# Steady loop unrolled from two to four pairs per trip, with the per-step work of the scalar and vector engines rearranged and the drain steps rebalanced

A Trainium2 kernel in raw Bass, reviewed for correctness before it was run.

## The reference

~~~python
import numpy as np
import jax
import jax.numpy as jnp
def _softmax(x, axis=-1):
    return jax.nn.softmax(x, axis=axis)
def _gelu(x):
    return jax.nn.gelu(x, approximate=True)
def _silu(x):
    return jax.nn.silu(x)
def _sigmoid(x):
    return jax.nn.sigmoid(x)
def _layernorm(x, axis=-1, eps=1e-05):
    m = jnp.mean(x, axis=axis, keepdims=True)
    v = jnp.var(x, axis=axis, keepdims=True)
    return (x - m) / jnp.sqrt(v + eps)
def _scatter_add(tgt, idx, src, axis=0):
    return tgt.at[idx].add(src)
def _segment_sum(src, seg, n):
    return jax.ops.segment_sum(src, seg, n)
kernel_name = 'mk_adj_resnorm_d2_adj_r2_251bb5'
def setup_inputs(seed: int=0):
    np.random.seed(seed)
    _w = jnp.asarray
    def _rec_inputs():
        import jax
        import jax.numpy as jnp
        _gk = jax.random.key(seed)
        x = -0.0003929 + 0.9999 * jax.random.normal(jax.random.fold_in(_gk, 1), (64, 128, 256), jnp.float32)
        _a = jax.random.bernoulli(jax.random.fold_in(_gk, 2), 0.03125, (64, 128, 128))
        _a = jnp.logical_or(_a, jnp.eye(128, dtype=bool))
        _af = _a.astype(jnp.float32)
        _af = _af * jax.random.uniform(jax.random.fold_in(_gk, 3), (64, 128, 128), jnp.float32, 0.05, 1)
        adj = _af
        return (x, adj)
    x, adj = _rec_inputs()
    def _L0_gnn_setup():
        import jax, jax.numpy as jnp
        import numpy as np
        EPS = 1e-06
        key = jax.random.key(seed)
        k1, k2, k3 = jax.random.split(key, 3)
        B, N, F, O = (8, 2048, 256, 256)
        x = jax.random.normal(k1, (B, N, F), dtype=jnp.float32)
        adj = jax.random.uniform(k2, (B, N, N), dtype=jnp.float32)
        W = jax.random.normal(k3, (O, 2 * F), dtype=jnp.float32) * (1.0 / np.sqrt(2 * F))
        return {'x': x, 'adj': adj, 'W': W}
    _L0_gnn_all = _L0_gnn_setup()
    _L0_gnn_in = {k: v for k, v in _L0_gnn_all.items() if k in ('W',)}
    del _L0_gnn_all
    def _L1_gnn_setup():
        import jax, jax.numpy as jnp
        import numpy as np
        EPS_LN = 1e-05
        def hypergraph_conv(x, adj, W, b):
            N, C, _ = adj.shape
            H = (adj != 0).astype(x.dtype)
            w = adj.reshape(N, -1)[:, :C]
            xw = jnp.einsum('ncd,hd->nch', x, W)
            Dn = jnp.einsum('nce,ne->nc', H, w)
            Dn = jnp.where(Dn > 0, 1.0 / Dn, 0.0)
            Be = H.sum(axis=1)
            Be = jnp.where(Be > 0, 1.0 / Be, 0.0)
            m = Be[:, :, None] * jnp.einsum('nce,nch->neh', H, xw)
            out = Dn[:, :, None] * jnp.einsum('nce,neh->nch', H, m)
            return out + b
        def layer_norm(x, g, b):
            mu = jnp.mean(x, axis=-1, keepdims=True)
            var = jnp.var(x, axis=-1, keepdims=True)
            return (x - mu) * jax.lax.rsqrt(var + EPS_LN) * g + b
        key = jax.random.key(seed)
        ks = jax.random.split(key, 4)
        N, C, Din, Dh, Dout = (16, 512, 256, 512, 256)
        x = jax.random.normal(ks[0], (N, C, Din), dtype=jnp.float32)
        adj = jax.random.uniform(ks[1], (N, C, C), dtype=jnp.float32, minval=0.1, maxval=1.0)
        W1 = jax.random.normal(ks[2], (Dh, Din), dtype=jnp.float32) * (1.0 / np.sqrt(Din))
        b1 = jnp.zeros((Dh,), dtype=jnp.float32)
        gamma = jnp.ones((Dh,), dtype=jnp.float32)
        beta = jnp.zeros((Dh,), dtype=jnp.float32)
        W2 = jax.random.normal(ks[3], (Dout, Dh), dtype=jnp.float32) * (1.0 / np.sqrt(Dh))
        b2 = jnp.zeros((Dout,), dtype=jnp.float32)
        return {'x': x, 'adj': adj, 'W1': W1, 'b1': b1, 'gamma': gamma, 'beta': beta, 'W2': W2, 'b2': b2}
    _L1_gnn_all = _L1_gnn_setup()
    _L1_gnn_in = {k: v for k, v in _L1_gnn_all.items() if k in ('W1', 'b1', 'gamma', 'beta', 'W2', 'b2')}
    del _L1_gnn_all
    return {'x': x, 'adj': adj, 'L0_gnn_W': _L0_gnn_in['W'], 'L1_gnn_W1': _L1_gnn_in['W1'], 'L1_gnn_b1': _L1_gnn_in['b1'], 'L1_gnn_gamma': _L1_gnn_in['gamma'], 'L1_gnn_beta': _L1_gnn_in['beta'], 'L1_gnn_W2': _L1_gnn_in['W2'], 'L1_gnn_b2': _L1_gnn_in['b2']}
def reference(x, adj, L0_gnn_W, L1_gnn_W1, L1_gnn_b1, L1_gnn_gamma, L1_gnn_beta, L1_gnn_W2, L1_gnn_b2):
    import jax
    import jax.numpy as jnp
    def _L0_gnn_ref(x, adj, W):
        import jax, jax.numpy as jnp
        import numpy as np
        EPS = 1e-06
        deg = jnp.sum(adj, axis=-1, keepdims=True)
        agg = jnp.einsum('bij,bjf->bif', adj, x) / jnp.maximum(deg, EPS)
        cat = jnp.concatenate([x, agg], axis=2)
        out = jnp.einsum('bnf,of->bno', cat, W)
        return jax.nn.relu(out)
    def _L1_gnn_ref(x, adj, W1, b1, gamma, beta, W2, b2):
        import jax, jax.numpy as jnp
        import numpy as np
        EPS_LN = 1e-05
        def hypergraph_conv(x, adj, W, b):
            N, C, _ = adj.shape
            H = (adj != 0).astype(x.dtype)
            w = adj.reshape(N, -1)[:, :C]
            xw = jnp.einsum('ncd,hd->nch', x, W)
            Dn = jnp.einsum('nce,ne->nc', H, w)
            Dn = jnp.where(Dn > 0, 1.0 / Dn, 0.0)
            Be = H.sum(axis=1)
            Be = jnp.where(Be > 0, 1.0 / Be, 0.0)
            m = Be[:, :, None] * jnp.einsum('nce,nch->neh', H, xw)
            out = Dn[:, :, None] * jnp.einsum('nce,neh->nch', H, m)
            return out + b
        def layer_norm(x, g, b):
            mu = jnp.mean(x, axis=-1, keepdims=True)
            var = jnp.var(x, axis=-1, keepdims=True)
            return (x - mu) * jax.lax.rsqrt(var + EPS_LN) * g + b
        h = jax.nn.relu(hypergraph_conv(x, adj, W1, b1))
        h = layer_norm(h, gamma, beta)
        y = hypergraph_conv(h, adj, W2, b2)
        return y + x
    x = _layernorm(x + _L0_gnn_ref(x, adj, L0_gnn_W), axis=-1)
    x = _layernorm(x + _L1_gnn_ref(x, adj, L1_gnn_W1, L1_gnn_b1, L1_gnn_gamma, L1_gnn_beta, L1_gnn_W2, L1_gnn_b2), axis=-1)
    return x
_drawn_inputs = setup_inputs
def setup_inputs(seed=0):
    import zlib
    import numpy as np
    out = dict(_drawn_inputs(seed))
    spreads = {'L1_gnn_b1': (0.0, 0.1),
     'L1_gnn_gamma': (1.0, 0.2),
     'L1_gnn_beta': (0.0, 0.1),
     'L1_gnn_b2': (0.0, 0.1)}
    factors = {}
    for name, (base, spread) in spreads.items():
        noise = np.random.default_rng([zlib.crc32(name.encode()), seed]).standard_normal(out[name].shape)
        drawn = base * np.exp(spread * noise) if base else spread * noise
        out[name] = jnp.asarray(drawn.astype(out[name].dtype))
    for name, factor in factors.items():
        out[name] = (out[name] * factor).astype(out[name].dtype)
    return out
~~~

## The kernel before

This version passed the check below.

Parts that the change does not touch are left out, as marked.

~~~python
import concourse.bass as bass
from concourse import mybir
from contextlib import ExitStack
def gnn_hypergraph_kernel(nc: bass.Bass, x: bass.AP, adj: bass.AP, gnn_w: bass.AP, w1: bass.AP,
                          b1: bass.AP, gamma: bass.AP, beta: bass.AP, w2: bass.AP, b2: bass.AP,
                          out: bass.AP):
    fp32 = mybir.dt.float32
    fp32r = mybir.dt.float32r
    bf16 = mybir.dt.bfloat16
    ALU = mybir.AluOpType
    ACT = mybir.ActivationFunctionType
    AX = mybir.AxisListType
    GRAPHS, P, D = x.shape
    HID = w1.shape[0]
    KD = D // P
    KH = HID // P
    PAIRS = GRAPHS // 2
    EPS_DEG = 1e-6
    EPS_LN = 1e-5
    TINY = 1.17549435e-38
    STAT = D + 2
    x_d = x.rearrange("(n g) p d -> n p g d", g=2)
# ... lines 23 to 25 left out
    with ctx:
        def sb(name, shape, dt=fp32):
            return ctx.enter_context(nc.sbuf_tensor(name, shape, dt))
        def sem(name):
            return ctx.enter_context(nc.semaphore(name))
# ... lines 31 to 78 left out
        x1_b2 = sb("x1_b2", [P, 2, 2, D])
        u_t = [sb(f"u_t_{part}", [P, KD, 2, P], fp32r) for part in ("high", "low")]
        h = sb("h", [P, KH, 2, P])
        h_split = [sb(f"h_{part}", [P, KH, 2, P], fp32r) for part in ("high", "low")]
# ... lines 83 to 88 left out
        veps_h = sb("veps_h", [P, 2])
        rstd_h = sb("rstd_h", [P, 2])
        q_sb = sb("q_sb", [P, 2, D])
        q_split = [sb(f"q_{part}", [P, 2, D], fp32r) for part in ("high", "low")]
        pre2 = sb("pre2", [P, 2, 2, D])
        stats2 = sb("stats2", [P, 2, 6])
        mv2 = sb("mv2", [P, 2, 2])
        veps2 = sb("veps2", [P, 2])
        rstd2 = sb("rstd2", [P, 2, 2])
        shift2 = sb("shift2", [P, 2, 2])
        out_sb = sb("out_sb", [P, 2, 2, D])
        bank = [ctx.enter_context(nc.psum_tensor(f"bank{i}", [P, 512], fp32)) for i in range(8)]
        ps_adj_t = bank[0][:, 0:2 * P]
# ... lines 102 to 105 left out
        ps_y = [bank[3], bank[4]]
        ps_u_t = bank[5]
        ps_f = [bank[3][:, D:2 * D], bank[4][:, D:2 * D]]
        ps_z = [bank[6], bank[7]]
        ps_z_last = [bank[0], bank[2]]
        ps_q = [bank[6], bank[7]]
        s_w_in = [sem(f"w{i}_in") for i in range(3)]
        s_vectors_in = sem("vectors_in")
# ... lines 114 to 124 left out
        s_centred = sem("w2_centred")
        s_x_in = [sem(f"x_in{i}") for i in range(2)]
        s_adj_in = [sem(f"adj_in{i}") for i in range(2)]
        s_stored = [sem(f"stored{i}") for i in range(2)]
        s_sums = sem("sums_ready")
        s_safe = sem("safe_ready")
# ... lines 131 to 159 left out
        s_x1_b2 = sem("x1_b2_ready")
        s_u_ps = sem("u_in_psum")
        s_u_hi = sem("u_t_high_ready")
        s_u_t = sem("u_t_ready")
        s_z_ps = sem("z_in_psum")
# ... lines 165 to 173 left out
        s_var_h = sem("var_h_ready")
        s_veps_h = sem("veps_h_ready")
        s_rstd_h = sem("rstd_h_ready")
        s_q = sem("q_ready")
        s_q_hi = sem("q_high_ready")
        s_q_lo = sem("q_low_ready")
        s_f_ps = sem("f_in_psum")
        s_pre2 = sem("pre2_ready")
        s_stats2 = sem("stats2_ready")
        s_mv2 = sem("mv2_ready")
        s_veps2 = sem("veps2_ready")
        s_rstd2 = sem("rstd2_ready")
        s_shift2 = sem("shift2_ready")
        s_out = sem("out_ready")
        CONSTS = 10
        HIGH, LOW = 0, 1
        PASSES = ((HIGH, HIGH), (HIGH, LOW), (LOW, HIGH))
        H_ORDER = [[(HIGH, 0), (HIGH, 1), (LOW, 0), (LOW, 1)], [(HIGH, 2), (HIGH, 3)], [(LOW, 2), (LOW, 3)]]
        def nth(i, c, per=1, k=0):
            return 2 * per * i + (per * c + k + 1)
        def loads(i, c):
            return 16 * i + 16 * (c // 2 + 1)
        def run(eng, step):
            for t in range(4):
                step(0, t)
            with eng.Fori(2, PAIRS // 2 - 2) as i:
                step(i, 0)
                step(i, 1)
            for t in range(PAIRS - 4, PAIRS + 3):
                step(0, t)
        def is_step(i, c, t):
            return isinstance(i, int) and c == t
        def live(i, c):
            return not isinstance(i, int) or 0 <= c < PAIRS
        def is_drain(i, c):
            return isinstance(i, int) and c >= PAIRS
        def splits_q(i, c):
            return live(i, c) and not is_drain(i, c + 2)
        def is_last(i, c):
            return is_step(i, c, PAIRS - 1)
        def z_banks(i, c):
            return ps_z_last if is_last(i, c) else ps_z
        def later(i, c, least):
            return not isinstance(i, int) or c >= least
        def sum_squares(ops, eng, i, c):
            for b in range(2):
                eng.wait_ge(s_h_sq, nth(i, c, 2, b))
                ops.tensor_tensor(h_sq2[:, b], h_sq[:, 2 * b], h_sq[:, 2 * b + 1], ALU.add).then_inc(s_h_sq2, 1)
            eng.wait_ge(s_h_sq2, nth(i, c, 2, 1))
            ops.tensor_tensor(h_sq1[:, :], h_sq2[:, 0], h_sq2[:, 1], ALU.add).then_inc(s_h_sq1, 1)
        block = ctx.enter_context(nc.Block())
        @block.sync
        def _(sp):
            def load_adj(i, c):
                slot = c % 2
                if later(i, c, 2):
                    sp.wait_ge(s_prep, nth(i, c - 2, 2, 1))
                    sp.wait_ge(s_adj_n, nth(i, c - 2, 2, 1))
                sp.dma_start(adj_sb[:, slot], adj_d[2 * i + c]).then_inc(s_adj_in[slot], 16)
                for g in range(2):
                    row = adj_d[2 * i + c, 0:1, g, :].to_broadcast([P, P])
                    sp.dma_start(hub_sb[:, slot, g], row).then_inc(s_adj_in[slot], 16)
            def load_x(i, c):
                slot = c % 2
                if later(i, c, 2):
                    sp.wait_ge(s_pre1, nth(i, c - 2, 2, 1))
                sp.dma_start(x_sb[:, slot], x_d[2 * i + c]).then_inc(s_x_in[slot], 16)
            load_x(0, 0)
            sp.dma_start(w0_raw[:, :, :], gnn_w.rearrange("(b p) f -> p b f", p=P)).then_inc(s_w_in[0], 16)
            load_adj(0, 0)
            sp.dma_start(w1_raw[:, :, :], w1.rearrange("(b p) f -> p b f", p=P)).then_inc(s_w_in[1], 16)
            load_x(0, 1)
            load_adj(0, 1)
            with nc.allow_non_contiguous_dma(reason="three vectors of 512, once"):
                for col, vec in ((b1_col, b1), (gamma_col, gamma), (beta_col, beta)):
                    sp.dma_start(col[:, :], vec.rearrange("(k p) -> p k", p=P)).then_inc(s_vectors_in, 16)
            sp.dma_start(b2_rows[:, :], b2.rearrange("(a d) -> a d", a=1).to_broadcast([P, D])).then_inc(s_vectors_in, 16)
            sp.dma_start(w2_raw[:, :, :], w2.rearrange("(b p) f -> p b f", p=P)).then_inc(s_w_in[2], 16)
            load_adj(0, 2)
            def step(i, c):
                if live(i, c + 3):
                    load_adj(i, c + 3)
                if live(i, c + 2):
                    load_x(i, c + 2)
                if live(i, c - 3):
                    sp.wait_ge(s_out, nth(i, c - 3, 2, 1))
                    sp.dma_start(out_d[2 * i + (c - 3)], out_sb[:, (c - 3) % 2]).then_inc(s_stored[(c - 3) % 2], 16)
            run(sp, step)
            for slot in range(2):
                sp.wait_ge(s_stored[slot], 16 * (PAIRS // 2))
        @block.gpsimd
        def _(pool):
            nc.gpsimd.memset(ident[:, :], 0.0).then_inc(s_consts, 1)
            nc.gpsimd.memset(ident_ones[:, 0:P], 0.0).then_inc(s_consts, 1)
            nc.gpsimd.memset(ones_col[:, :], 1.0).then_inc(s_consts, 1)
            nc.gpsimd.memset(ident_ones[:, P:P + 2], 1.0).then_inc(s_consts, 1)
            nc.gpsimd.memset(minus_half[:, :], -0.5).then_inc(s_consts, 1)
            nc.gpsimd.memset(floors[:, 0:2], EPS_DEG).then_inc(s_consts, 1)
            nc.gpsimd.memset(floors[:, 2:4], TINY).then_inc(s_consts, 1)
            nc.gpsimd.memset(w2g[:, :, D:D + 2], 1.0).then_inc(s_consts, 1)
            pool.wait_ge(s_consts, 8)
            for m in (ident, ident_ones):
                nc.gpsimd.affine_select(out=m[:, 0:P], in_=m[:, 0:P], compare_op=ALU.not_equal, fill=1.0,
                                        base=0, pattern=[[-1, P]], channel_multiplier=1).then_inc(s_consts, 1)
            pool.wait_ge(s_consts, CONSTS)
# ... lines 279 to 281 left out
            def low_part(low, full, high, s_low):
                nc.gpsimd.tensor_tensor(low, full, high.bitcast(fp32), ALU.subtract).then_inc(s_low, 1)
            def widen(wide, col):
                nc.gpsimd.tensor_copy(wide[:, :, :], col[:, :].unsqueeze(2).to_broadcast([P, KH, P])).then_inc(s_wide, 1)
            def step(i, c):
                if live(i, c):
                    pool.wait_ge(s_adj_hi, nth(i, c))
                    slot = c % 2
                    low_part(adj_t_split[LOW][:, slot], adj_t[:, :], adj_t_split[HIGH][:, slot], s_adj_lo)
                if is_step(i, c, 0):
                    widen(gamma_wide, gamma_col)
                if live(i, c - 2):
                    inverse_root(i, c - 2, rstd_h[:, :], veps_h, s_veps_h, s_rstd_h)
                if splits_q(i, c - 2):
                    if later(i, c - 2, 1):
                        pool.wait_ge(s_f_ps, nth(i, c - 3, 2, 1))
                    for g in range(2):
                        pool.wait_ge(s_q_hi, nth(i, c - 2, 2, g))
                        low_part(q_split[LOW][:, g], q_sb[:, g], q_split[HIGH][:, g], s_q_lo)
                if is_step(i, c, 1):
                    pool.wait_ge(s_w_hi[2], 1)
                    low_part(w2c[LOW][:, :], w2g[:, :], w2c[HIGH][:, :], s_w_lo[2])
                if live(i, c - 3):
                    inverse_root(i, c - 3, rstd2[:, (c - 3) % 2], veps2, s_veps2, s_rstd2)
                if splits_q(i, c - 1):
                    pool.wait_ge(s_g_hi, nth(i, c - 1))
                    slot = (c - 1) % 2
                    low_part(g_split[LOW][:, slot], g_sb[:, slot], g_split[HIGH][:, slot], s_g_lo)
                if live(i, c):
                    inverse_root(i, c, rstd1[:, :], veps1, s_veps1, s_rstd1)
                if live(i, c - 1) and not is_last(i, c - 1):
                    sum_squares(nc.gpsimd, pool, i, c - 1)
                if live(i, c):
# ... lines 315 to 317 left out
                    if later(i, c, 2):
                        pool.wait_ge(s_pre2, nth(i, c - 2, 2, 1))
                    for g in range(2):
                        nc.gpsimd.tensor_tensor(x1_b2[:, c % 2, g], x1[:, g], b2_half[:, :], ALU.add)\
                            .then_inc(s_x1_b2, 1)
            pool.wait_ge(s_vectors_in, 16 * 4)
            widen(beta_wide, beta_col)
            run(pool, step)
        @block.scalar
        def _(act):
            def copy_adj_t(i, c):
                act.wait_ge(s_adj_ps, nth(i, c))
                if later(i, c, 1):
                    act.wait_ge(s_adj_lo, nth(i, c - 1))
                nc.scalar.activation(adj_t[:, :], ps_adj_t, ACT.Copy).then_inc(s_adj_t, 1)
                nc.scalar.activation(adj_t_split[HIGH][:, c % 2], ps_adj_t, ACT.Copy).then_inc(s_adj_hi, 1)
                nc.scalar.activation(edges_dn_t[:, :], ps_edn_t, ACT.Copy).then_inc(s_edn_t, 1)
            def scale_adj(i, c):
                act.wait_ge(s_recips, nth(i, c))
                for g in range(2):
                    nc.scalar.activation(adj_n[:, g], adj_sb[:, c % 2, g], ACT.Copy, scale=recips[:, g:g + 1])\
                        .then_inc(s_adj_n, 1)
            def scale_edges(i, c):
                act.wait_ge(s_be, nth(i, c))
                for g in range(2):
                    nc.scalar.activation(edges_be_t[:, g], ps_edges_t[:, g, 0:P], ACT.Copy, scale=be[:, g:g + 1])\
                        .then_inc(s_ebe_t, 1)
            def relu_h(i, c, b):
                act.wait_ge(s_z_ps, nth(i, c, KH, 2 * b + 1))
                for m in (2 * b, 2 * b + 1):
                    nc.scalar.activation(h[:, m], z_banks(i, c)[b][:, (m % 2) * 2 * P:(m % 2 + 1) * 2 * P],
                                         ACT.Relu, bias=b1_col[:, m:m + 1]).then_inc(s_h, 1)
                act.wait_ge(s_h, nth(i, c, KH, 2 * b + 1))
                part = slice(2 * b, 2 * b + 2)
                nc.scalar.activation(h_split[HIGH][:, part], h[:, part], ACT.Copy).then_inc(s_h_hi, 1)
            def square_h(b):
                part = slice(2 * b, 2 * b + 2)
                nc.scalar.activation(h_sq[:, part], h[:, part], ACT.Square).then_inc(s_h_sq, 1)
            def copy_w2():
                for j in range(2):
                    act.wait_ge(s_w_ps[2], j + 1)
                    nc.scalar.activation(w2t[:, 2 * j:2 * j + 2], bank[6 + j][:, :], ACT.Copy).then_inc(s_w2t, 1)
            def scale_w2():
                act.wait_ge(s_w2t, 2)
                for k in range(KH):
                    nc.scalar.activation(w2g[:, k, 0:D], w2t[:, k, :], ACT.Copy, scale=gamma_col[:, k:k + 1])\
                        .then_inc(s_w2g, 1)
            def copy_x_t(i, c):
                act.wait_ge(s_x_ps, nth(i, c))
                nc.scalar.activation(x_t[HIGH][:, :], ps_x_t[:, :], ACT.Copy).then_inc(s_x_hi, 1)
            def high_parts(n, parts, banks):
                for k in range(KD):
                    act.wait_ge(s_w_ps[n], k + 1)
                    nc.scalar.activation(parts[HIGH][:, k], banks[k][:, :], ACT.Copy).then_inc(s_w_hi[n], 1)
            def step(i, c):
                if live(i, c - 1):
                    act.wait_ge(s_u_ps, nth(i, c - 1))
                    nc.scalar.activation(u_t[HIGH][:, :], ps_u_t[:, :], ACT.Copy).then_inc(s_u_hi, 1)
                if splits_q(i, c - 1):
                    if later(i, c - 1, 2):
                        act.wait_ge(s_f_ps, nth(i, c - 3, 2, 1))
                    slot = (c - 1) % 2
                    nc.scalar.activation(g_split[HIGH][:, slot], g_sb[:, slot], ACT.Copy).then_inc(s_g_hi, 1)
                if live(i, c):
                    for g in range(2):
                        act.wait_ge(s_y_ps, nth(i, c, 2, g))
                        nc.scalar.activation(yb[HIGH][:, g], ps_y[g][:, D:2 * D], ACT.Copy).then_inc(s_yb_hi, 1)
                if is_step(i, c, 0):
                    copy_adj_t(0, 0)
                    scale_edges(0, 0)
                    copy_w2()
                if is_step(i, c, 1):
                    act.wait_ge(s_centred, 1)
                    nc.scalar.activation(w2c[HIGH][:, :], w2g[:, :], ACT.Copy).then_inc(s_w_hi[2], 1)
                if splits_q(i, c - 2):
                    if later(i, c - 2, 1):
                        act.wait_ge(s_f_ps, nth(i, c - 3, 2, 1))
                    for g in range(2):
                        act.wait_ge(s_q, nth(i, c - 2, 2, g))
                        nc.scalar.activation(q_split[HIGH][:, g], q_sb[:, g], ACT.Copy).then_inc(s_q_hi, 1)
                if live(i, c):
                    act.wait_ge(s_g_ps, nth(i, c))
                    nc.scalar.activation(g_sb[:, c % 2], ps_g, ACT.Copy).then_inc(s_g, 1)
                if live(i, c + 1):
                    copy_x_t(i, c + 1)
                    scale_adj(i, c + 1)
                if is_step(i, c, 0):
                    scale_w2()
                if live(i, c - 1):
                    relu_h(i, c - 1, 0)
                    relu_h(i, c - 1, 1)
                    square_h(0)
                    square_h(1)
                if live(i, c + 1):
                    copy_adj_t(i, c + 1)
                    scale_edges(i, c + 1)
                if live(i, c - 3):
                    act.wait_ge(s_shift2, nth(i, c - 3))
                    if later(i, c - 3, 2):
                        act.wait_ge(s_stored[(c - 3) % 2], loads(i, c - 5))
                    for g in range(2):
                        nc.scalar.activation(out_sb[:, (c - 3) % 2, g], pre2[:, (c - 3) % 2, g], ACT.Identity,
                                             bias=shift2[:, (c - 3) % 2, g:g + 1],
                                             scale=rstd2[:, (c - 3) % 2, g:g + 1]).then_inc(s_out, 1)
            copy_x_t(0, 0)
            high_parts(0, wab, ps_y)
            scale_adj(0, 0)
            high_parts(1, w1t, ps_z)
            act.wait_ge(s_vectors_in, 16 * 4)
            run(act, step)
        @block.vector
        def _(dve):
            def low_part(parts, full, s_high, s_low, value):
                dve.wait_ge(s_high, value)
                nc.vector.tensor_tensor(parts[LOW][:, :], full, parts[HIGH][:, :].bitcast(fp32), ALU.subtract)\
                    .then_inc(s_low, 1)
            def low_parts(n, parts, banks):
                for k in range(KD):
                    dve.wait_ge(s_w_hi[n], k + 1)
                    nc.vector.tensor_tensor(parts[LOW][:, k], banks[k][:, :], parts[HIGH][:, k].bitcast(fp32),
                                            ALU.subtract).then_inc(s_w_lo[n], 1)
            def centre_w2():
                dve.wait_ge(s_beta_ps, 1)
                nc.vector.tensor_copy(beta_w2[:, :], bank[7][:, 0:D]).then_inc(s_beta_w2, 1)
                dve.wait_ge(s_sum_ps, 1)
                dve.wait_ge(s_w2g, KH)
                nc.vector.scalar_tensor_tensor(
                    out=w2g[:, :, 0:D], in0=bank[6][:, 0:D].unsqueeze(1).to_broadcast([P, KH, D]), scalar=-1.0 / HID,
                    in1=w2g[:, :, 0:D], op0=ALU.mult, op1=ALU.add).then_inc(s_centred, 1)
            def sum_adj(i, c):
                slot = c % 2
                a = adj_sb[:, slot]
                dve.wait_ge(s_adj_in[slot], 3 * loads(i, c))
                nc.vector.tensor_reduce(sums[:, 0:2], a, AX.X, ALU.add).then_inc(s_sums, 1)
                for g in range(2):
                    nc.vector.scalar_tensor_tensor(
                        out=picked[:, g], in0=adj_sb[:, slot, g], scalar=0.0, in1=hub_sb[:, slot, g],
                        op0=ALU.not_equal, op1=ALU.mult, accum_out=sums[:, 2 + g:3 + g]).then_inc(s_sums, 1)
                if later(i, c, 1):
                    dve.wait_ge(s_adj_ps, nth(i, c - 1))
                nc.vector.tensor_scalar(edges[:, :], a, 0.0, None, ALU.not_equal).then_inc(s_prep, 1)
            def invert_sums(i, c):
                dve.wait_ge(s_sums, nth(i, c, 3, 2))
                nc.vector.tensor_tensor(safe[:, :], sums[:, :], floors[:, :], ALU.max).then_inc(s_safe, 1)
                dve.wait_ge(s_safe, nth(i, c))
                if later(i, c, 1):
                    dve.wait_ge(s_adj_n, nth(i, c - 1, 2, 1))
                nc.vector.reciprocal(recips[:, :], safe[:, :]).then_inc(s_recips, 1)
            def scale_edges(i, c):
                dve.wait_ge(s_recips, nth(i, c))
                nc.vector.scalar_tensor_tensor(out=dn[:, :], in0=sums[:, 2:4], scalar=0.0, in1=recips[:, 2:4],
                                               op0=ALU.is_gt, op1=ALU.mult).then_inc(s_dn, 1)
                dve.wait_ge(s_dn, nth(i, c))
                nc.vector.tensor_tensor(edges_dn[:, :], edges[:, :], dn[:, :].unsqueeze(2).to_broadcast([P, 2, P]),
                                        ALU.mult).then_inc(s_prep, 1)
            def invert_counts(i, c):
                dve.wait_ge(s_adj_ps, nth(i, c))
                nc.vector.tensor_scalar(counts[:, :], ps_edges_t[:, :, P], 1.0, None, ALU.max).then_inc(s_counts, 1)
                dve.wait_ge(s_counts, nth(i, c))
                nc.vector.reciprocal(be[:, :], counts[:, :]).then_inc(s_be, 1)
            def gather(i, c, pre, stats, s_pre, s_stats):
                for g in range(2):
                    dve.wait_ge(s_pre, nth(i, c, 2, g))
                    nc.vector.bn_stats(stats[:, g], pre[:, g]).then_inc(s_stats, 1)
                dve.wait_ge(s_stats, nth(i, c, 2, 1))
            def merge(i, c, stats, mv, veps, s_mv, s_veps):
                for g in range(2):
                    nc.vector.bn_aggr(mv[:, g], stats[:, g]).then_inc(s_mv, 1)
                dve.wait_ge(s_mv, nth(i, c, 2, 1))
                nc.vector.tensor_scalar(veps[:, :], mv[:, :, 1], EPS_LN, None, ALU.add).then_inc(s_veps, 1)
            def low_h(i, c, b):
                dve.wait_ge(s_h_hi, nth(i, c, 2, b))
                part = slice(2 * b, 2 * b + 2)
                nc.vector.tensor_tensor(h_split[LOW][:, part], h[:, part], h_split[HIGH][:, part].bitcast(fp32),
                                        ALU.subtract).then_inc(s_h_lo, 1)
            def low_yb(i, c, g):
                dve.wait_ge(s_yb_hi, nth(i, c, 2, g))
                nc.vector.tensor_tensor(yb[LOW][:, g], ps_y[g][:, D:2 * D], yb[HIGH][:, g].bitcast(fp32),
                                        ALU.subtract).then_inc(s_yb, 1)
            def scale_q(i, c, g):
                nc.vector.scalar_tensor_tensor(
                    out=q_sb[:, g], in0=ps_q[g][:, 0:D], scalar=rstd_h[:, g:g + 1], in1=beta_w2[:, :],
                    op0=ALU.mult, op1=ALU.add).then_inc(s_q, 1)
            def add_residual(i, c):
                dve.wait_ge(s_x1_b2, nth(i, c, 2, 1))
                if later(i, c, 2):
                    dve.wait_ge(s_out, nth(i, c - 2, 2, 1))
                for g in range(2):
                    dve.wait_ge(s_f_ps, nth(i, c, 2, g))
                    nc.vector.scalar_tensor_tensor(
                        out=pre2[:, c % 2, g], in0=x1_b2[:, c % 2, g], scalar=2.0, in1=ps_f[g],
                        op0=ALU.mult, op1=ALU.add).then_inc(s_pre2, 1)
                gather(i, c, pre2[:, c % 2], stats2, s_pre2, s_stats2)
            def low_u(i, c):
                low_part(u_t, ps_u_t[:, :], s_u_hi, s_u_t, nth(i, c))
            def step(i, c):
                if live(i, c):
                    low_yb(i, c, 0)
                if live(i, c - 2):
                    dve.wait_ge(s_rstd_h, nth(i, c - 2))
                    if splits_q(i, c - 3) and later(i, c - 2, 1):
                        dve.wait_ge(s_q_lo, nth(i, c - 3, 2, 1))
                    elif is_drain(i, c - 1):
                        dve.wait_ge(s_f_ps, nth(i, c - 3, 2, 1))
                    scale_q(i, c - 2, 0)
                if live(i, c):
                    low_yb(i, c, 1)
                if live(i, c - 2):
                    scale_q(i, c - 2, 1)
                if is_step(i, c, 0):
                    invert_counts(0, 0)
                    sum_adj(0, 1)
                    invert_sums(0, 1)
                if live(i, c - 3):
                    merge(i, c - 3, stats2, mv2, veps2, s_mv2, s_veps2)
                if live(i, c + 1):
                    scale_edges(i, c + 1)
                if live(i, c):
                    dve.wait_ge(s_x_in[c % 2], loads(i, c))
                    for g in range(2):
                        dve.wait_ge(s_p_ps, nth(i, c, 2, g))
                        nc.vector.scalar_tensor_tensor(
                            out=pre1[:, g], in0=ps_y[g][:, 0:D], scalar=0.0, in1=x_sb[:, c % 2, g],
                            op0=ALU.max, op1=ALU.add).then_inc(s_pre1, 1)
                    gather(i, c, pre1, stats1, s_pre1, s_stats1)
                if live(i, c + 1):
                    low_part(x_t, ps_x_t[:, :], s_x_hi, s_x_t, nth(i, c + 1))
                if live(i, c):
                    merge(i, c, stats1, mv1, veps1, s_mv1, s_veps1)
                if live(i, c - 3):
                    dve.wait_ge(s_rstd2, nth(i, c - 3))
                    nc.vector.scalar_tensor_tensor(out=shift2[:, (c - 3) % 2], in0=mv2[:, :, 0], scalar=-1.0,
                                                   in1=rstd2[:, (c - 3) % 2],
                                                   op0=ALU.mult, op1=ALU.mult).then_inc(s_shift2, 1)
                if live(i, c - 1):
                    low_h(i, c - 1, 0)
                if is_step(i, c, 0):
                    dve.wait_ge(s_vectors_in, 16 * 4)
                    nc.vector.tensor_scalar(b2_half[:, :], b2_rows[:, :], 0.5, None, ALU.mult).then_inc(s_b2_half, 1)
                if live(i, c):
                    dve.wait_ge(s_rstd1, nth(i, c))
                    if later(i, c, 1):
                        dve.wait_ge(s_x1_b2, nth(i, c - 1, 2, 1))
                    for g in range(2):
                        nc.vector.tensor_scalar(x1[:, g], pre1[:, g], mv1[:, g, 0:1], rstd1[:, g:g + 1],
                                                ALU.subtract, ALU.mult).then_inc(s_x1, 1)
                if live(i, c - 1):
                    low_h(i, c - 1, 1)
                if live(i, c + 1):
                    invert_counts(i, c + 1)
                if is_last(i, c - 1):
                    sum_squares(nc.vector, dve, i, c - 1)
                if live(i, c - 2) and not is_last(i, c - 1):
                    add_residual(i, c - 2)
                if live(i, c + 2):
                    sum_adj(i, c + 2)
                if is_last(i, c):
                    low_u(i, c)
                if live(i, c - 1):
                    dve.wait_ge(s_q_ps, nth(i, c - 1))
                    for g in range(2):
                        nc.vector.tensor_copy(hsum[:, g], ps_q[g][:, D:D + 3:2]).then_inc(s_hsum, 1)
                if live(i, c + 2):
                    invert_sums(i, c + 2)
                if live(i, c - 1):
                    dve.wait_ge(s_hsum, nth(i, c - 1, 2, 1))
                    nc.vector.scalar_tensor_tensor(out=mean_sq[:, :], in0=hsum[:, :, 0], scalar=1.0 / HID ** 2,
                                                   in1=hsum[:, :, 0], op0=ALU.mult, op1=ALU.mult).then_inc(s_mean_sq, 1)
                    dve.wait_ge(s_mean_sq, nth(i, c - 1))
                    nc.vector.scalar_tensor_tensor(out=var_h[:, :], in0=hsum[:, :, 1], scalar=1.0 / HID,
                                                   in1=mean_sq[:, :], op0=ALU.mult, op1=ALU.subtract).then_inc(s_var_h, 1)
                    dve.wait_ge(s_var_h, nth(i, c - 1))
                    nc.vector.tensor_scalar(veps_h[:, :], var_h[:, :], 0.0, EPS_LN, ALU.max, ALU.add).then_inc(s_veps_h, 1)
                if is_last(i, c - 1):
                    add_residual(i, c - 2)
                if is_step(i, c, 0):
                    centre_w2()
                if live(i, c) and not is_last(i, c):
                    low_u(i, c)
            dve.wait_ge(s_consts, CONSTS)
# ... lines 598 to 602 left out
            low_parts(1, w1t, ps_z)
            run(dve, step)
        @block.tensor
        def _(pe):
# ... lines 607 to 633 left out
            def turn_x(i, c):
                slot = c % 2
                pe.wait_ge(s_x_in[slot], loads(i, c))
                if later(i, c, 1):
                    pe.wait_ge(s_x_t, nth(i, c - 1))
                for g in range(2):
                    for k in range(KD):
                        last = nc.tensor.transpose(ps_x_t[:, (g * KD + k) * P:(g * KD + k + 1) * P],
                                                   x_sb[:, slot, g, k * P:(k + 1) * P], ident[:, :])
                last.then_inc(s_x_ps, 1)
            def turn_adj(i, c):
# ... lines 645 to 655 left out
            def product(dst, blocks, left, right, added=False):
                for n, (a, b) in enumerate(PASSES):
                    for k in range(blocks):
                        last = mm(dst, left(a, k), right(b, k), start=(n == 0 and k == 0 and not added),
                                  stop=(n == len(PASSES) - 1 and k == blocks - 1), skip_group_check=added)
                return last
            def move_u(i, c):
                pe.wait_ge(s_g, nth(i, c))
                for g in range(2):
                    pe.wait_ge(s_x1, nth(i, c, 2, g))
                    for k in range(KD):
                        last = mm(ps_u_t[:, (k * 2 + g) * P:(k * 2 + g + 1) * P], x1[:, g, k * P:(k + 1) * P],
                                  g_sb[:, c % 2, g, :], start=True, stop=True)
                last.then_inc(s_u_ps, 1)
            def step(i, c):
                if live(i, c):
                    pe.wait_ge(s_x_t, nth(i, c))
                    for g in range(2):
                        if later(i, c, 1):
                            pe.wait_ge(s_pre1, nth(i, c - 1, 2, g))
                        if later(i, c, 3):
                            pe.wait_ge(s_pre2, nth(i, c - 3, 2, g))
                        last = product(ps_y[g][:, :], KD, lambda a, k: x_t[a][:, g, k, :], lambda b, k: wab[b][:, k, :])
                        last.then_inc(s_y_ps, 1)
# ... lines 680 to 699 left out
                if live(i, c - 1):
# ... lines 701 to 704 left out
                    if later(i, c - 1, 1) and z_banks(i, c - 1) is ps_z:
                        pe.wait_ge(s_q, nth(i, c - 2, 2, 1))
                    for m in range(KH):
                        last = product(z_banks(i, c - 1)[m // 2][:, (m % 2) * 2 * P:(m % 2 + 1) * 2 * P], KD,
                                       lambda a, k: w1t[a][:, k, m * P:(m + 1) * P], lambda b, k: u_t[b][:, k])
                        last.then_inc(s_z_ps, 1)
                if splits_q(i, c - 2):
# ... lines 712 to 720 left out
                if live(i, c - 1):
                    if is_step(i, c, 1):
                        pe.wait_ge(s_w_lo[2], 1)
                    for order in H_ORDER:
                        if is_last(i, c) and order is H_ORDER[1]:
                            move_u(i, c)
                        for g in range(2):
                            if is_drain(i, c) and order is H_ORDER[0]:
                                pe.wait_ge(s_q, nth(i, c - 2, 2, g))
                            if g == 1 and order is H_ORDER[0]:
                                pe.wait_ge(s_h, nth(i, c - 1, KH, KH - 1))
# ... lines 732 to 744 left out
                if is_drain(i, c) and live(i, c - 2):
                    for g in range(2):
                        pe.wait_ge(s_q, nth(i, c - 2, 2, g))
                        if live(i, c - 3):
                            pe.wait_ge(s_pre2, nth(i, c - 3, 2, g))
                        mm(ps_f[g], g_sb[:, c % 2, g, :], q_sb[:, g, :], start=True, stop=True).then_inc(s_f_ps, 1)
            turn_x(0, 0)
            turn_w0()
# ... lines 753 to 755 left out
_INS = ['x', 'adj', 'L0_gnn_W', 'L1_gnn_W1', 'L1_gnn_b1', 'L1_gnn_gamma', 'L1_gnn_beta', 'L1_gnn_W2', 'L1_gnn_b2']
_OUTS = [((64, 128, 256), 'float32')]
def kernel(**inputs):
# ... lines 759 to 764 left out
    for name in _INS:
        a = _np.ascontiguousarray(inputs[name])
        arrays[f"in_{name}_dram"] = a
        args.append(nc.dram_tensor(f"in_{name}_dram", a.shape, _mybir.dt.from_np(a.dtype), kind="ExternalInput").ap())
    for i, (shape, dtype) in enumerate(_OUTS):
        dt = _mybir.dt.from_np(_np.dtype(dtype))
        args.append(nc.dram_tensor(f"out_{i}_dram", shape, dt, kind="ExternalOutput").ap())
# ... lines 772 to 776 left out
~~~

## The change

The change runs the steady state in trips of four pairs instead of two, so fewer loop edges are paid. It evacuates the high part of `ps_u_t` at the end of the step that produces it, groups both `scale_q` halves, and puts `x1` ahead of `shift2` on the vector engine. In the drain it delays one statistics gather. It also gives the second graph of the last pair's output normalisation to the vector engine, so that two engines finish the tail together.

~~~diff
--- before.py
+++ after.py
@@ -188,18 +188,19 @@
         CONSTS = 10
         HIGH, LOW = 0, 1
         PASSES = ((HIGH, HIGH), (HIGH, LOW), (LOW, HIGH))
         H_ORDER = [[(HIGH, 0), (HIGH, 1), (LOW, 0), (LOW, 1)], [(HIGH, 2), (HIGH, 3)], [(LOW, 2), (LOW, 3)]]
+        UNROLL = 4
         def nth(i, c, per=1, k=0):
-            return 2 * per * i + (per * c + k + 1)
+            return UNROLL * per * i + (per * c + k + 1)
         def loads(i, c):
-            return 16 * i + 16 * (c // 2 + 1)
+            return UNROLL // 2 * 16 * i + 16 * (c // 2 + 1)
         def run(eng, step):
             for t in range(4):
                 step(0, t)
-            with eng.Fori(2, PAIRS // 2 - 2) as i:
-                step(i, 0)
-                step(i, 1)
+            with eng.Fori(4 // UNROLL, (PAIRS - 4) // UNROLL) as i:
+                for c in range(UNROLL):
+                    step(i, c)
             for t in range(PAIRS - 4, PAIRS + 3):
                 step(0, t)
         def is_step(i, c, t):
             return isinstance(i, int) and c == t
@@ -228,17 +229,17 @@
                 slot = c % 2
                 if later(i, c, 2):
                     sp.wait_ge(s_prep, nth(i, c - 2, 2, 1))
                     sp.wait_ge(s_adj_n, nth(i, c - 2, 2, 1))
-                sp.dma_start(adj_sb[:, slot], adj_d[2 * i + c]).then_inc(s_adj_in[slot], 16)
-                for g in range(2):
-                    row = adj_d[2 * i + c, 0:1, g, :].to_broadcast([P, P])
+                sp.dma_start(adj_sb[:, slot], adj_d[UNROLL * i + c]).then_inc(s_adj_in[slot], 16)
+                for g in range(2):
+                    row = adj_d[UNROLL * i + c, 0:1, g, :].to_broadcast([P, P])
                     sp.dma_start(hub_sb[:, slot, g], row).then_inc(s_adj_in[slot], 16)
             def load_x(i, c):
                 slot = c % 2
                 if later(i, c, 2):
                     sp.wait_ge(s_pre1, nth(i, c - 2, 2, 1))
-                sp.dma_start(x_sb[:, slot], x_d[2 * i + c]).then_inc(s_x_in[slot], 16)
+                sp.dma_start(x_sb[:, slot], x_d[UNROLL * i + c]).then_inc(s_x_in[slot], 16)
             load_x(0, 0)
             sp.dma_start(w0_raw[:, :, :], gnn_w.rearrange("(b p) f -> p b f", p=P)).then_inc(s_w_in[0], 16)
             load_adj(0, 0)
             sp.dma_start(w1_raw[:, :, :], w1.rearrange("(b p) f -> p b f", p=P)).then_inc(s_w_in[1], 16)
@@ -256,9 +257,9 @@
                 if live(i, c + 2):
                     load_x(i, c + 2)
                 if live(i, c - 3):
                     sp.wait_ge(s_out, nth(i, c - 3, 2, 1))
-                    sp.dma_start(out_d[2 * i + (c - 3)], out_sb[:, (c - 3) % 2]).then_inc(s_stored[(c - 3) % 2], 16)
+                    sp.dma_start(out_d[UNROLL * i + (c - 3)], out_sb[:, (c - 3) % 2]).then_inc(s_stored[(c - 3) % 2], 16)
             run(sp, step)
             for slot in range(2):
                 sp.wait_ge(s_stored[slot], 16 * (PAIRS // 2))
         @block.gpsimd
@@ -369,11 +370,8 @@
                 for k in range(KD):
                     act.wait_ge(s_w_ps[n], k + 1)
                     nc.scalar.activation(parts[HIGH][:, k], banks[k][:, :], ACT.Copy).then_inc(s_w_hi[n], 1)
             def step(i, c):
-                if live(i, c - 1):
-                    act.wait_ge(s_u_ps, nth(i, c - 1))
-                    nc.scalar.activation(u_t[HIGH][:, :], ps_u_t[:, :], ACT.Copy).then_inc(s_u_hi, 1)
                 if splits_q(i, c - 1):
                     if later(i, c - 1, 2):
                         act.wait_ge(s_f_ps, nth(i, c - 3, 2, 1))
                     slot = (c - 1) % 2
@@ -410,13 +408,16 @@
                     square_h(1)
                 if live(i, c + 1):
                     copy_adj_t(i, c + 1)
                     scale_edges(i, c + 1)
+                if live(i, c):
+                    act.wait_ge(s_u_ps, nth(i, c))
+                    nc.scalar.activation(u_t[HIGH][:, :], ps_u_t[:, :], ACT.Copy).then_inc(s_u_hi, 1)
                 if live(i, c - 3):
                     act.wait_ge(s_shift2, nth(i, c - 3))
                     if later(i, c - 3, 2):
                         act.wait_ge(s_stored[(c - 3) % 2], loads(i, c - 5))
-                    for g in range(2):
+                    for g in range(1 if is_last(i, c - 3) else 2):
                         nc.scalar.activation(out_sb[:, (c - 3) % 2, g], pre2[:, (c - 3) % 2, g], ACT.Identity,
                                              bias=shift2[:, (c - 3) % 2, g:g + 1],
                                              scale=rstd2[:, (c - 3) % 2, g:g + 1]).then_inc(s_out, 1)
             copy_x_t(0, 0)
@@ -493,12 +494,13 @@
             def low_yb(i, c, g):
                 dve.wait_ge(s_yb_hi, nth(i, c, 2, g))
                 nc.vector.tensor_tensor(yb[LOW][:, g], ps_y[g][:, D:2 * D], yb[HIGH][:, g].bitcast(fp32),
                                         ALU.subtract).then_inc(s_yb, 1)
-            def scale_q(i, c, g):
-                nc.vector.scalar_tensor_tensor(
-                    out=q_sb[:, g], in0=ps_q[g][:, 0:D], scalar=rstd_h[:, g:g + 1], in1=beta_w2[:, :],
-                    op0=ALU.mult, op1=ALU.add).then_inc(s_q, 1)
+            def scale_q(i, c):
+                for g in range(2):
+                    nc.vector.scalar_tensor_tensor(
+                        out=q_sb[:, g], in0=ps_q[g][:, 0:D], scalar=rstd_h[:, g:g + 1], in1=beta_w2[:, :],
+                        op0=ALU.mult, op1=ALU.add).then_inc(s_q, 1)
             def add_residual(i, c):
                 dve.wait_ge(s_x1_b2, nth(i, c, 2, 1))
                 if later(i, c, 2):
                     dve.wait_ge(s_out, nth(i, c - 2, 2, 1))
@@ -506,9 +508,8 @@
                     dve.wait_ge(s_f_ps, nth(i, c, 2, g))
                     nc.vector.scalar_tensor_tensor(
                         out=pre2[:, c % 2, g], in0=x1_b2[:, c % 2, g], scalar=2.0, in1=ps_f[g],
                         op0=ALU.mult, op1=ALU.add).then_inc(s_pre2, 1)
-                gather(i, c, pre2[:, c % 2], stats2, s_pre2, s_stats2)
             def low_u(i, c):
                 low_part(u_t, ps_u_t[:, :], s_u_hi, s_u_t, nth(i, c))
             def step(i, c):
                 if live(i, c):
@@ -518,13 +519,13 @@
                     if splits_q(i, c - 3) and later(i, c - 2, 1):
                         dve.wait_ge(s_q_lo, nth(i, c - 3, 2, 1))
                     elif is_drain(i, c - 1):
                         dve.wait_ge(s_f_ps, nth(i, c - 3, 2, 1))
-                    scale_q(i, c - 2, 0)
+                    scale_q(i, c - 2)
                 if live(i, c):
                     low_yb(i, c, 1)
-                if live(i, c - 2):
-                    scale_q(i, c - 2, 1)
+                if is_last(i, c - 2):
+                    gather(i, c - 3, pre2[:, (c - 3) % 2], stats2, s_pre2, s_stats2)
                 if is_step(i, c, 0):
                     invert_counts(0, 0)
                     sum_adj(0, 1)
                     invert_sums(0, 1)
@@ -543,33 +544,38 @@
                 if live(i, c + 1):
                     low_part(x_t, ps_x_t[:, :], s_x_hi, s_x_t, nth(i, c + 1))
                 if live(i, c):
                     merge(i, c, stats1, mv1, veps1, s_mv1, s_veps1)
+                if live(i, c - 1):
+                    low_h(i, c - 1, 0)
+                if is_step(i, c, 0):
+                    dve.wait_ge(s_vectors_in, 16 * 4)
+                    nc.vector.tensor_scalar(b2_half[:, :], b2_rows[:, :], 0.5, None, ALU.mult).then_inc(s_b2_half, 1)
+                if live(i, c):
+                    dve.wait_ge(s_rstd1, nth(i, c))
+                    if later(i, c, 1):
+                        dve.wait_ge(s_x1_b2, nth(i, c - 1, 2, 1))
+                    for g in range(2):
+                        nc.vector.tensor_scalar(x1[:, g], pre1[:, g], mv1[:, g, 0:1], rstd1[:, g:g + 1],
+                                                ALU.subtract, ALU.mult).then_inc(s_x1, 1)
+                if live(i, c - 1):
+                    low_h(i, c - 1, 1)
                 if live(i, c - 3):
                     dve.wait_ge(s_rstd2, nth(i, c - 3))
                     nc.vector.scalar_tensor_tensor(out=shift2[:, (c - 3) % 2], in0=mv2[:, :, 0], scalar=-1.0,
                                                    in1=rstd2[:, (c - 3) % 2],
                                                    op0=ALU.mult, op1=ALU.mult).then_inc(s_shift2, 1)
-                if live(i, c - 1):
-                    low_h(i, c - 1, 0)
-                if is_step(i, c, 0):
-                    dve.wait_ge(s_vectors_in, 16 * 4)
-                    nc.vector.tensor_scalar(b2_half[:, :], b2_rows[:, :], 0.5, None, ALU.mult).then_inc(s_b2_half, 1)
-                if live(i, c):
-                    dve.wait_ge(s_rstd1, nth(i, c))
-                    if later(i, c, 1):
-                        dve.wait_ge(s_x1_b2, nth(i, c - 1, 2, 1))
-                    for g in range(2):
-                        nc.vector.tensor_scalar(x1[:, g], pre1[:, g], mv1[:, g, 0:1], rstd1[:, g:g + 1],
-                                                ALU.subtract, ALU.mult).then_inc(s_x1, 1)
-                if live(i, c - 1):
-                    low_h(i, c - 1, 1)
+                if is_last(i, c - 3):
+                    dve.wait_ge(s_stored[(c - 3) % 2], loads(i, c - 5))
+                    nc.vector.tensor_scalar(out_sb[:, (c - 3) % 2, 1], pre2[:, (c - 3) % 2, 1], mv2[:, 1, 0:1],
+                                            rstd2[:, (c - 3) % 2, 1:2], ALU.subtract, ALU.mult).then_inc(s_out, 1)
                 if live(i, c + 1):
                     invert_counts(i, c + 1)
                 if is_last(i, c - 1):
                     sum_squares(nc.vector, dve, i, c - 1)
                 if live(i, c - 2) and not is_last(i, c - 1):
                     add_residual(i, c - 2)
+                    gather(i, c - 2, pre2[:, c % 2], stats2, s_pre2, s_stats2)
                 if live(i, c + 2):
                     sum_adj(i, c + 2)
                 if is_last(i, c):
                     low_u(i, c)
~~~

## The check

The check is the build for the chip, then a run in the instruction-level simulator with its race detector on. The run must end, and the outputs must be finite and agree with the reference within bounds. The ways it can end:

A. it passes
B. a data race: two accesses to the same memory (SBUF, PSUM or DRAM) that nothing orders, a PSUM bank conflict among them
C. a semaphore race: a wait that different increments can meet, or an increment or clear that is not ordered with a wait and can change what the wait sees
D. deadlock or hang: instructions wait on each other for ever, whether the build finds the cycle, the simulator stops, or the run times out
E. NaN or inf turns up in an output or on the way
F. wrong values: finite, but they differ from the reference by more than the check allows
G. a read of memory that was never written or still holds another tile's data, or an access out of bounds
H. the build refuses the kernel: no space, an operand or instruction that the hardware rules do not allow, or a check of the builder such as low-precision accumulation
I. the chip stops the program with an error

## The review, before the run

**Loop arithmetic.** PAIRS is 32. The prologue covers pairs 0–3, `Fori(1, 7)` covers 4·1+0 to 4·6+3, which is 4–27, and the epilogue runs steps 28–34. `nth` becomes `per*(4i+c)+k+1`. `loads` becomes 16·(2i + c//2 + 1), which equals 16·((4i+c)//2 + 1) for negative offsets too. Slots use `c % 2`, and 4i is even. The DRAM indices reach 4·6+3+3 = 30 inside the loop. Safe.

**`u_t[HIGH]` moved to the end of the step.** On ScalarE the only real reordering is `u_hi(c)` ahead of `out(c-3)`.
- Overwriting `u_t[HIGH]` needs z(c-1) finished. `s_u_ps(c)` comes from `move_u(c)`, which PE issues after z(c-1) and completes in order.
- `move_u(c)` needs `s_g(c)` and `s_x1(c)`, both produced earlier in step c, so there is no cycle.
- `out(c-3)` is needed by SP's store in step c and by `add_residual(c-1)` in step c+1, each through its explicit `s_out` wait.
- At step 31 the early `low_u` finds `u_hi(31)` no later than before.

**`scale_q` grouped.** Both halves come after the `s_q_lo` or `s_f_ps` wait that protects `q_sb`. PE still waits for `s_q` before it rewrites banks 6 and 7. Safe.

**`gather` split out.** Pair 30 is gathered in step 33, before `merge(30)`. Pair 31 is gathered at the end of step 33, after that merge. The single `stats2` buffer and the order of `s_stats2` counts hold.

**`shift2` later.** `mv2` is next rewritten in the following step on the same engine, and between the two `gather(c-2)` waits for `s_stats2`, whose increments come after `shift2`. Pool's `rstd2` and `rstd1` do not depend on `shift2`. Safe.

**Last output half on VectorE.** `out_sb[:, 1, 1]` is protected by `s_stored[1] >= loads(0, 29)` = 16·15 = 240, which is exactly the store of pair 29. Its inputs `pre2`, `mv2` and `rstd2` are all waited for. The formula (pre2 − mean)·rstd matches the ScalarE form.

**`s_out` counts.** ScalarE gives 62 increments for pairs 0–30 and one for pair 31. VectorE gives one more. The total is 64, which the last store waits for, so nothing hangs.

**Least trusted place: `s_out` now has two producers.** SP stores pair 30 after `sp.wait_ge(s_out, nth(i, c - 3, 2, 1))`, which is `s_out >= 62`. That is sound only if the first 62 increments are ScalarE's for pairs 0–30. So VectorE's increment for pair 31 must be ordered after `out(30)`. The candidate orderings are these:
- `add_residual(31)` waits for `s_out` of pair 29, which is 60.
- The new `s_stored[1] >= 240` proves that pair 29 was stored. SP issued that store after `s_out >= 60`.
- `rstd2(31)` comes from Pool after `veps2(31)`, which descends from VectorE's own work.
- `f(31)` on PE waits for `s_q(31)` and `s_pre2(30)`, neither of which involves `out(30)`.
- `out(30)` waits for `shift2(30)` from VectorE, but VectorE never waits back for it.

None of these covers increments 61 and 62. If ScalarE has finished only graph 0 of pair 30 (61), VectorE's increment makes 62. SP may then store pair 30 while ScalarE is still writing `out_sb[:, 0, 1]`. In likely timing ScalarE is well ahead, because VectorE must still do a residual, a gather, a merge and a Pool round trip. The values would probably be right, but no edge enforces it.

The older mixed-producer case, `sum_squares` on VectorE for the last pair, is ordered. VectorE has already waited for `s_q_ps(30)`, which needs Pool's sums for pair 30. The new case has no such edge, so a race detector that checks which increments can satisfy a wait should report it. A separate semaphore, or a VectorE wait for `s_out >= 62`, would close it.

Chances: A 0.27, B 0.04, C 0.60, D 0.03, E 0.01, F 0.02, G 0.01, H 0.01, I 0.01.

Forecast: C.

## The result

The version failed with a semaphore race.

~~~text
SemaphoreRace: DVE (I-2259) increments semaphore 186:out_ready from 62 to 63 and is not ordered after SP (I-263)'s wait for it >= 62, which can be met by Activation (I-1210) (incremented it to 61), Activation (I-1211) (incremented it to 62) and also by Activation (I-1210) (incremented it to 61) and this update: on hardware the wait may pass after either.
~~~

## The repair

A later version passed the same check. Against the failing version:

~~~diff
--- before.py
+++ after.py
@@ -560,18 +560,19 @@
                 if live(i, c - 1):
                     low_h(i, c - 1, 1)
                 if live(i, c - 3):
                     dve.wait_ge(s_rstd2, nth(i, c - 3))
                     nc.vector.scalar_tensor_tensor(out=shift2[:, (c - 3) % 2], in0=mv2[:, :, 0], scalar=-1.0,
                                                    in1=rstd2[:, (c - 3) % 2],
                                                    op0=ALU.mult, op1=ALU.mult).then_inc(s_shift2, 1)
                 if is_last(i, c - 3):
                     dve.wait_ge(s_stored[(c - 3) % 2], loads(i, c - 5))
+                    dve.wait_ge(s_out, nth(i, c - 4, 2, 1))
                     nc.vector.tensor_scalar(out_sb[:, (c - 3) % 2, 1], pre2[:, (c - 3) % 2, 1], mv2[:, 1, 0:1],
                                             rstd2[:, (c - 3) % 2, 1:2], ALU.subtract, ALU.mult).then_inc(s_out, 1)
                 if live(i, c + 1):
                     invert_counts(i, c + 1)
                 if is_last(i, c - 1):
                     sum_squares(nc.vector, dve, i, c - 1)
                 if live(i, c - 2) and not is_last(i, c - 1):
                     add_residual(i, c - 2)
                     gather(i, c - 2, pre2[:, c % 2], stats2, s_pre2, s_stats2)
~~~

## Why

**The fault.** `s_out` gained a second producer while one of its waits still assumed a single producer. Before the change, ScalarE made every increment in program order, two per pair. A count of 62 could then only mean that both halves of pair 30 had been written.

Two pieces of the change break this. In ScalarE's step, `for g in range(1 if is_last(i, c - 3) else 2):` leaves out graph 1 of pair 31. In VectorE's step, the new `if is_last(i, c - 3):` block writes that half and ends in `.then_inc(s_out, 1)`.

**The counts.** With i = 0, `nth(0, 30, 2, 1)` is 2·30 + 1 + 1 = 62, and `nth(0, 31, 2, 1)` is 64. ScalarE takes the count to 61 and 62 for graphs 0 and 1 of pair 30, and adds one more for graph 0 of pair 31. VectorE adds one for graph 1 of pair 31.

In step 33 SP runs `sp.wait_ge(s_out, nth(i, c - 3, 2, 1))`, which is a wait for 62, and then stores slot 0 of `out_sb`. By this count Activation I-1210 and I-1211 in the message are the two halves of pair 30, and I-2259 is VectorE's new instruction.

**What fails to order them.** Before its increment in step 34, VectorE has these relevant waits:
- `add_residual` for pair 31 waits for `s_out` of pair 29, which is 60.
- The new `dve.wait_ge(s_stored[(c - 3) % 2], loads(i, c - 5))` waits for 16·15 = 240, the store of pair 29. SP issued that store after `s_out` reached 60.
- `s_rstd2` and `s_f_ps` for pair 31 follow from VectorE, Pool and PE work, and from ScalarE work that comes before its output of pair 30. None of the lines shown makes them wait for ScalarE's output of pair 30.

VectorE does produce `shift2` for pair 30, which ScalarE needs. That edge runs from VectorE to ScalarE and holds nothing back on VectorE. The value 62 can therefore be 60 plus I-1210 plus I-1211, or 60 plus I-1210 plus VectorE's update. These are the two sets that the tool names.

In the simulated run VectorE moved the count "from 62 to 63", so ScalarE got there first. The tool objects to the order that nothing forbids.

**The repair.** One line is added, `dve.wait_ge(s_out, nth(i, c - 4, 2, 1))`. At c = 34 it is a wait for 62. VectorE's own increment comes after it, so only ScalarE's first 62 increments can satisfy it, and ScalarE makes them in order. VectorE can no longer supply the 61st or 62nd count.

SP's wait for 62 then means again that pair 30 is complete. This is a real ordering of the increments, so it cures the fault rather than hiding it.

The final wait for 64 needs all 64 increments, so the order of the last two does not matter. The added wait closes no cycle. ScalarE's output of pair 30 needs `shift2` of pair 30, which VectorE issues in step 33, and the store of pair 28.

**What has nothing to do with it.** The `UNROLL` arithmetic in `nth`, `loads`, `run` and the DRAM indices, the moved `u_t[HIGH]` copy, the grouped `scale_q`, the separated `gather` and the later `shift2` all stay as they were in the version that passed.

**Not settled.** The run does not show how close VectorE can come to overtaking ScalarE in real timing. Giving VectorE's half its own semaphore would also separate the counts; that is not run.

## On a chip

It could do harm: if VectorE's increment landed before ScalarE finished graph 1 of pair 30, SP could store slot 0 while that half was unfinished or still held pair 28, giving wrong output. This rests on the code and on the Trainium skill's page "Trainium Architecture — The Big Picture", by which engines run in parallel and synchronise only through semaphores. Whether chip timing ever reaches that order is not shown. VectorE must do a residual, a gather, a merge and a round trip through Pool first, which favours ScalarE by a margin that was not measured.

## The review in hindsight

The review was right in letter and in place. The step that decided it was to treat the total and the order of `s_out` as separate questions. It found the total of 64 sound, then asked which increments could meet the wait for 62.

It listed the candidate orderings and concluded "None of these covers increments 61 and 62." Its scenario, 61 from ScalarE and then "VectorE's increment makes 62", is the alternative set in the tool's message. Of its two proposed cures, "a VectorE wait for `s_out >= 62`" is the line that the repair adds.

It also noticed that the new `s_stored` wait reaches only pair 29. That wait protects the slot being written, but does not order the counts of pair 30, which lies in the other slot.

## What to carry to other kernels

When work is moved from one engine to another and keeps its increment on the same semaphore, a correct total is not enough. For every wait on that semaphore, ask whether one producer's increment could stand in for one of the other's that the wait is meant to cover. A wait that protects the buffer slot need not order the count. Check that the new producer's increment is ordered after the counts that those waits are meant to cover, or goes to a semaphore of its own.
